# A change to a kernel

A Trainium2 kernel in Tile. Each change is traced through the code before it is run; then its result is given, and at the end why.

## The inputs

From the reference program:

~~~python
kernel_name = 'mk_decoder_preln_d1_seqx_r4_2af991'
~~~

The reference program's inputs, by name, type and shape:

~~~text
x: float32 [4, 512, 512]
ctx_2048: float32 [4, 64, 512]
L0_attn_Wq: float32 [2048, 512]
L0_attn_Wk: float32 [2048, 512]
L0_attn_Wv: float32 [2048, 512]
L0_attn_Wa: float32 [16, 512]
L0_attn_Wb: float32 [16, 512]
L0_attn_Wg: float32 [2048, 512]
L0_attn_Wo: float32 [512, 2048]
L0_attn_cw_q: float32 [2048, 4]
L0_attn_cb_q: float32 [2048]
L0_attn_cw_k: float32 [2048, 4]
L0_attn_cb_k: float32 [2048]
L0_attn_cw_v: float32 [2048, 4]
L0_attn_cb_v: float32 [2048]
L0_attn_A_log: float32 [16]
L0_attn_dt_bias: float32 [16]
L0_attn_norm_w: float32 [2048]
L0_xattn_Wq: float32 [512, 512]
L0_xattn_bq: float32 [512]
L0_xattn_Wkv: float32 [512, 1024]
L0_xattn_bkv: float32 [1024]
L0_xattn_Wp: float32 [512, 512]
L0_xattn_bp: float32 [512]
L0_ffn_ln1_w: float32 [512]
L0_ffn_ln2_w: float32 [512]
L0_ffn_wq: float32 [512, 2048]
L0_ffn_wk: float32 [512, 512]
L0_ffn_wv: float32 [512, 512]
L0_ffn_wo: float32 [2048, 512]
L0_ffn_qnorm_w: float32 [2048]
L0_ffn_knorm_w: float32 [512]
L0_ffn_router_w: float32 [512, 8]
L0_ffn_router_bias: float32 [8]
L0_ffn_wg: float32 [8, 512, 256]
L0_ffn_wu: float32 [8, 512, 256]
L0_ffn_wd: float32 [8, 256, 512]
~~~

## The kernel

This version passes the check below. Parts that the changes do not touch are left out, as marked.

~~~python
import itertools
from contextlib import ExitStack
import numpy as np
import concourse.bass as bass
import concourse.tile as tile
from concourse import mybir
from concourse._compat import with_exitstack
F32 = mybir.dt.float32
BF16 = mybir.dt.bfloat16
AF = mybir.ActivationFunctionType
ALU = mybir.AluOpType
AX = mybir.AxisListType
PSUM = bass.MemoryType.PSUM
DRAM = bass.MemoryType.DRAM
P = 128
B, S, D = 4, 512, 512
NT = B * S // P
TB = S // P
KD = D // P
H1 = 16
HG = 2
NHG = H1 // HG
VD = H1 * P
M = 256
H2, HD2 = 16, 32
MAGIC = 1.5 * 2.0**23
LN255 = float(np.log(255.0))
H3, KV3, RD = 16, 4, 64
# ... lines 29 to 35 stand in the diff
    r, c = np.arange(P)[:, None], np.arange(P)[None, :]
    t[:, C_ID] = r == c
    ta[:, C_UP] = r <= c
    ta[:, C_LO] = r > c
# ... lines 40 to 46 stand in the diff
    cos, sin = np.cos(ang), np.sin(ang)
    rope = np.concatenate([cos, cos, -sin, sin], axis=1).reshape(TB, P, P)
    t[:, C_ROPE : C_ROPE + TB] = rope.transpose(1, 0, 2)
    t[:, C_RANK, :NE] = np.arange(NE, 0, -1)
    t[:, C_RANK, NE : 2 * NE] = np.arange(NE) * B * S
# ... lines 52 to 55 left out
    n = NE * (B * S + P) // P
    rows = np.zeros((P, n, 2), np.float32)
    rows[:, :, 0] = B * S + (np.arange(P * n) % P).reshape(P, n)
    t[:, C_LIST:].reshape(P, -1)[:, : 2 * n] = rows.reshape(P, 2 * n)
    return ta, t
def row(ap, shape):
    return ap.partition_broadcast(shape[0])
@with_exitstack
def decoder(ctx: ExitStack, tc: tile.TileContext, a: dict, out: bass.AP):
# ... lines 65 to 67 left out
    const = ctx.enter_context(tc.tile_pool(name="const", bufs=1))
    tab = const.tile([P, C_LIST, P], F32, name="tab")
    nc.scalar.dma_start(tab[:, C_ID, :], a["tables"][:, C_ID, :])
    ident = tab[:, C_ID, :]
    ident_i = const.tile([P, P], BF16, name="ident_i")
    nc.vector.tensor_copy(ident_i, ident)
    x_sv = const.tile([P, KD], F32, name="x_sv")
    mhalf = const.tile([P, 64], F32, name="mhalf")
    nc.vector.memset(mhalf, -0.5)
    def over(ap, n):
        return ap.unsqueeze(1).to_broadcast([P, n, ap.shape[1]])
    def along(ap, n):
# ... lines 80 to 86 stand in the diff
        n = src.shape[1]
        mv = pool.tile([P, 4, 2], F32, name="ln_mv")
        for i in range(n):
            st = pool.tile([P, 6], F32, name="ln_st")
            nc.vector.bn_stats(st, src[:, i, :])
            nc.vector.bn_aggr(mv[:, i, :], st)
# ... lines 93 to 95 left out
        for i in range(n):
            nc.vector.tensor_scalar(dst[:, i, :], src[:, i, :], mv[:, i, 0:1], rs[:, i : i + 1], ALU.subtract, ALU.mult)
    def chain(*gs):
        for g in gs:
            yield from g
    steps = {"first_o": 3, "cross": 30, "qkv": 12, "rest_of": 4, "route": 10, "load": 26}
    steps.update((f"attention{c}", n) for c, n in enumerate((37, 41, 53, 57)))
    def weave(*streams):
        todo = []
        for n, stream in enumerate(streams):
            stream = list(stream)
            todo.append([stream[0][0], n, 0, stream])
        while todo:
            t = min(todo, key=lambda t: t[:2])
            _, length, g, kind = t[3][0]
# ... lines 111 to 123 left out
        for _ in range(n):
            yield
    def run(*gs):
        for g in gs:
            for _ in g:
                pass
# ... lines 130 to 132 left out
    def turns(*gs):
        gs = [(g, n) for g, n in gs if g is not None]
        while gs:
# ... lines 136 to 139 left out
            gs = left
            yield
    dram = ctx.enter_context(tc.tile_pool(name="dram", bufs=1, space=DRAM))
# ... lines 143 to 146 left out
    def transposed(src, pool, name, bufs=2):
        kind, eye = (F32, ident) if src.dtype == F32 else (BF16, ident_i)
        tp = p_b.tile([P, KD, P], kind, name="pb")
        for kd in range(KD):
# ... lines 151 to 154 left out
    def levels(dst, src, s, n, width, pool, by=1.0):
# ... lines 156 to 166 left out
    x_kT_d, x_val_d = dram.tile([P, 3, KD, M], BF16, name="x_kT_d"), dram.tile([P, 2, D], BF16, name="x_val_d")
    ao = ctx.enter_context(tc.tile_pool(name="a_o", bufs=2))
# ... lines 169 to 182 left out
        pq = p_b.tile([P, D], F32, name="pb")
        for kd in range(KD):
# ... lines 185 to 195 left out
    def back(i):
# ... lines 197 to 199 left out
        def scores(g0, r0, out):
            ps = [p_b.tile([P, 2, M], F32, name="pb") for _ in range(2)]
# ... lines 202 to 224 left out
            tp = p_b.tile([P, 2, 2, 2, P], BF16, name="pb")
# ... lines 226 to 233 left out
        def weighted(g0, eTs):
            both_ = wz.tile([P, 2, 2, P], F32, name="x_by", bufs=1)
            wide, by = both_[:, 0], both_[:, 1]
# ... lines 237 to 239 left out
            ts = p_b.tile([P, 2, P], F32, name="pb")
# ... lines 241 to 243 left out
            pa = p_b.tile([P, 2, P], F32, name="pb")
# ... lines 245 to 252 left out
        for u in range(5):
# ... lines 254 to 263 left out
            if u > 0:
                yield from turned(es.pop(0), eTs)
            if u in (2, 4):
                yield from weighted(u - 2, eTs)
                eTs.clear()
        pw = p_b.tile([P, D], F32, name="pb")
        for kd in range(KD):
            nc.tensor.matmul(pw, aT[:, kd, :], wpj[:, kd, :], start=kd == 0, stop=kd == KD - 1)
# ... lines 272 to 277 left out
    with ExitStack() as st:
        keep = st.enter_context(tc.tile_pool(name="a_keep", bufs=1))
        seq = st.enter_context(tc.tile_pool(name="a_seq", bufs=2))
        live = st.enter_context(tc.tile_pool(name="a_live", bufs=6))
        w2 = st.enter_context(tc.tile_pool(name="a_2", bufs=2))
        small = st.enter_context(tc.tile_pool(name="a_small", bufs=4))
        second = st.enter_context(ExitStack())
        s2 = second.enter_context(tc.tile_pool(name="a_s2", bufs=1))
# ... lines 286 to 296 stand in the diff
        cb = pp[:, 192:240].rearrange("p (m h) -> p m h", m=3)
        nw = pp[:, 240:256]
        wab = keep.tile([P, KD, 32], F32, name="wab")
        nc.scalar.dma_start(wab, a["a_wab"])
        fold = keep.tile([P, 32], F32, name="fold")
        dtb = keep.tile([P, H1], F32, name="dtb")
        nc.scalar.dma_start(dtb, row(a["a_dt"], [P, H1]))
        alog = keep.tile([P, H1], F32, name="alog")
        nc.scalar.dma_start(alog, row(a["a_alog"], [P, H1]))
        CH = 129 * P
        BLK = 32 * P + 32
        SLOTS = 3
        at_d = [dram.tile([HG * TB, CH], F32, name=f"at_d{n}") for n in range(SLOTS)]
# ... lines 310 to 315 stand in the diff
            for t in inv_d:
                for d in t:
                    nc.sync.dma_start(d.rearrange("c (p x) -> p c x", p=P), over(zero, HG * TB))
        NB, CG = HG * TB * 4, 32 // GRP
        elim = [s2.tile([2 * GRP * NB] + s, F32, name=n) for n, s in (("iA", [32, 32]), ("iT", [32, CG]), ("iW", [(16 // GRP + 1) * 16]))]
        Yd = [keep.tile([P, TB, 64], F32, name=f"Y{n}") for n in range(2)]
# ... lines 322 to 328 left out
        def chunks(t):
            return t.rearrange("p c j -> p (c j)")
        def scale(dst, src, by, p):
            for c in range(TB):
                nc.scalar.activation(dst[:, c, :], src[:, c, :], AF.Identity, scale=by[:, p * TB + c : p * TB + c + 1])
        def behind(engine):
            return tc.issue_after(next(i for i in reversed(nc.cur_bb.bb.instructions) if i.engine == engine))
        for n in range(3):
            nc.vector.tensor_tensor(fold, ident[:, 0:32] if n == 0 else fold, ident[:, (n + 1) * 32 : (n + 2) * 32], ALU.add)
        seqs = {}
        def prologue(b):
            x = []
            def load(c):
                t = ao.tile([P, D], F32, name="xa", bufs=4) if b == 0 and c > 1 else ao.tile([P, D], F32, name="x_in", bufs=2)
                nc.sync.dma_start(t, x_t[:, b * TB + c, :])
                x.append(t)
            for c in range(TB if b == 0 else 2):
                load(c)
# ... lines 347 to 349 left out
            for g in norms_of[: TB if b == 0 else 1]:
                next(g)
            if b:
                yield
            for c in range(TB):
                t = x[c]
                run(norms_of[c])
                if b:
                    yield
                    if c + 1 < TB:
# ... lines 360 to 366 stand in the diff
                    nc.tensor.transpose(tp[:, kd, :], t[:, kd * P : (kd + 1) * P], ident)
                nc.scalar.copy(xnT[:, :, c * P : (c + 1) * P], tp)
                if b > 0 and c + 2 < TB:
                    load(c + 2)
                    norms_of.append(layernorm(x[c + 2].unsqueeze(1), x[c + 2].unsqueeze(1), small))
                yield
            parts = p_b.tile([P, S], F32, name="pb")
            for kd in range(KD):
                nc.tensor.matmul(parts[kd * 32 : (kd + 1) * 32, :], wab[:, kd, :], xnT[:, kd, :], start=True, stop=True)
            quarters = w2.tile([P, S], F32, name="cv", bufs=5)
            nc.scalar.copy(quarters, parts)
            yield
# ... lines 379 to 385 stand in the diff
            nc.vector.scalar_tensor_tensor(y, g_a, -1.0, g_a, ALU.mult, ALU.min)
            nc.scalar.activation(y, y, AF.Exp)
            yield
            nc.vector.tensor_scalar(w, y, 2.0, None, ALU.add)
            nc.vector.reciprocal(w, w)
# ... lines 391 to 399 left out
            nc.vector.scalar_tensor_tensor(y, g_a, 0.0, y, ALU.max, ALU.add)
            nc.vector.scalar_tensor_tensor(y, y, -1.0, along(alog, TB), ALU.mult, ALU.mult)
            nc.vector.tensor_scalar(lg, y, -200.0, None, ALU.max)
            yield
            lgf = lg.rearrange("p h i -> p (h i)")
            pg = p_b.tile([P, 3, H1 * TB], F32, name="pb")
            for n, m in enumerate((C_UP, C_LO, C_ONE)):
# ... lines 407 to 413 left out
            nc.vector.tensor_scalar(z, z, MAGIC, MAGIC, ALU.add, ALU.subtract)
# ... lines 415 to 422 left out
            n2 = small.tile([P, H1, TB], mybir.dt.int32, name="n2", bufs=1)
# ... lines 424 to 427 left out
            tp = p_b.tile([H1 * TB, 2, P], F32, name="pb")
            nc.tensor.transpose(tp[:, 0, :], w.rearrange("p h i -> p (h i)"), ident)
            nc.tensor.transpose(tp[:, 1, :], gam.rearrange("p h i -> p (h i)"), ident)
            gr = w2.tile([P, TB * 64], F32, name="Y6").rearrange("p (n t) -> p n t", n=2)[0 : H1 * TB]
            nc.scalar.copy(gr, tp)
            nc.gpsimd.memset(gr[:, 0, 0:1], 0.0)
            for n in range(2):
# ... lines 435 to 448 stand in the diff
            pj = p_b.tile([P, S], F32, name="pb")
            for kd in range(KD):
                nc.tensor.matmul(pj, wt[:, kd, p * P : (p + 1) * P], xnT[:, kd, :], start=kd == 0, stop=kd == KD - 1)
                if kd == 1:
                    yield
            if m == 3:
                nc.scalar.activation(dst, pj, AF.Silu)
                yield
                return
            ac = w2.tile([P, S], F32, name="cv", bufs=5)
            nc.scalar.activation(ac, pj, AF.Identity, bias=cb[:, m, h : h + 1], scale=cw[:, m, h, 3:4])
            yield
            for j in range(1, 4):
                nc.vector.scalar_tensor_tensor(ac[:, j:], pj[:, : S - j], cw[:, m, h, 3 - j : 4 - j], ac[:, j:], ALU.mult, ALU.add)
                if j == 2:
# ... lines 464 to 488 stand in the diff
                    nc.tensor.transpose(tp[:, c, :], kT[p][:, c * P : (c + 1) * P], ident)
                t = s1.tile([P, TB, P], F32, name="ktok")
                nc.scalar.copy(t, tp)
                kt.append(t)
                for c in range(TB):
                    nc.scalar.activation(tp[:, c, :], tp[:, c, :], AF.Square, accum_out=ss[:, p * TB + c : p * TB + c + 1])
                yield
            rk, ee, ke = (small.tile([P, HG * TB], F32, name=n, bufs=2) for n in ("rk", "ee", "ke"))
            nr = small.tile([P, HG * TB], F32, name="nr", bufs=4)
# ... lines 498 to 500 left out
            nc.gpsimd.tensor_tensor(ee, rk, rk, ALU.mult)
            nc.gpsimd.tensor_tensor(ee, ee, flat(beta), ALU.mult)
            nc.gpsimd.tensor_tensor(ke, ee, flat(gend), ALU.mult)
            nc.gpsimd.tensor_tensor(nr, ss, rk, ALU.mult)
# ... lines 505 to 511 stand in the diff
            for p in range(HG):
                scale(em[p], em[p], ee, p)
                pk = p_b.tile([P, TB, P], F32, name="pb")
                for c in range(TB):
                    k_ = kT[p][:, c * P : (c + 1) * P]
                    nc.tensor.matmul(pk[:, c, :], k_, k_, start=True, stop=True)
                at = live.tile([P, TB, P], F32, name="at", bufs=4)
                ats.append(at)
                nc.vector.scalar_tensor_tensor(at, pk, -1.0, em[p], ALU.mult, ALU.mult)
                nc.sync.dma_start(squares(at_d[m % SLOTS][p * TB : (p + 1) * TB]), at)
# ... lines 522 to 558 stand in the diff
                    nc.tensor.matmul(pss[c * 32 : (c + 1) * 32, p, :], tab_a[:, C_ONE, 0:32], sq[p][:, c * P : (c + 1) * P], start=True, stop=True)
            sr = small.tile([P, HG, P], F32, name="sr", bufs=1)
            nc.scalar.copy(sr, pss)
            rq = small.tile([P, HG * TB], F32, name="rq", bufs=2)
# ... lines 563 to 573 stand in the diff
            A, T, W = (t[m % 2 * nb : (m % 2 + 1) * nb] for t in elim)
            nc.sync.dma_start(T.rearrange("p t j -> p (t j)"), a["a_tables"][0:nb, C_INV:N_TAB_A, :].rearrange("p a b -> p (a b)"))
            for g in range(GRP):
                nc.sync.dma_start(A[g * NB : (g + 1) * NB], blocks(at_d[m % SLOTS]))
            inverses[m] = (A, T, W, ats)
        def stage2_inverse(m):
            nb = GRP * NB
            A, T, W, ats = inverses.pop(m)
            eng = nc.vector if m < 2 else nc.gpsimd
            for i in range(31):
                n, w = 31 - i, i // GRP + 1
                u = W[:, : n * w].rearrange("p (a b) -> p a b", a=n)
                eng.tensor_tensor(u, A[:, i, i + 1 :].unsqueeze(2).to_broadcast([nb, n, w]), T[:, i, :w].unsqueeze(1).to_broadcast([nb, n, w]), ALU.mult)
                eng.tensor_tensor(T[:, i + 1 :, :w], T[:, i + 1 :, :w], u, ALU.add)
                yield i
            dT, dX = inv_d[m % 2]
            with behind(mybir.EngineType.SP):
                for g in range(GRP):
                    nc.sync.dma_start(blocks(dT)[:, :, g * CG : (g + 1) * CG], T[g * NB : (g + 1) * NB])
                eng.tensor_copy(A[:, 0:CG, :], T.rearrange("p t j -> p j t"))
                for g in range(GRP):
                    nc.sync.dma_start(blocks(dX).rearrange("n (c g) t -> n g c t", g=GRP)[:, g], A[g * NB : (g + 1) * NB, 0:CG, :])
            yield 31
            t = w2.tile([P, HG * TB, P], F32, name="T", bufs=1)
            x = w2.tile([P, HG * TB, P], F32, name="X", bufs=2)
# ... lines 599 to 604 left out
        def inversions(m, turn):
            n, loaded, left = 0, 0, True
            while left or turn:
                for _ in range(1 if m else 1 + n % 2):
                    left = left and next(begun[m + 1], None) is not None
                n += 1
                loaded += m + 2 in inverses
                if turn and loaded > 4:
                    next(begun.setdefault(m + 2, stage2_inverse(m + 2)), None)
                yield
            begun.setdefault(m + 2, stage2_inverse(m + 2))
# ... lines 616 to 643 stand in the diff
        def grouped(t):
            return t.rearrange("p c (b k g) -> p (c b) g k", g=GRP, k=CG)
        def plain(t, by):
            return t.rearrange("p c (b x y) -> p (c b) x y", x=32 // by, y=by)
        def odd(t):
            return t.rearrange("p (b o j) -> p b o j", o=2, j=32)[:, :, 1, :]
        outs = {}
        def stage3(m):
            b, hg = divmod(m, NHG)
            xnT, beta, gam, ngam, gend, gall = seqs[b]
            kT, kd_, qg, pt, _, _ = keys.pop(m)
            Ts, Xs, ats = joined.pop(m)
            v_, gs = pairs.pop(m)
# ... lines 657 to 659 left out
            py = p_b.tile([P, TB, 32], F32, name="pb")
# ... lines 661 to 668 left out
            px = p_b.tile([P, TB, 96], F32, name="pb")
# ... lines 670 to 680 left out
            py = p_b.tile([P, TB, 64], F32, name="pb")
# ... lines 682 to 684 left out
            for p in range(HG):
                y = w2.tile([P, TB, 64], F32, name="Y6")
                nc.scalar.copy(plain(y[64:128], GRP), natural(py[half[1 - p]]))
                Y6.append(y)
            yield
            px = p_b.tile([P, TB, 64], F32, name="pb")
# ... lines 691 to 693 left out
            for p in range(HG):
                nc.scalar.copy(Xs[p][0:64, :, 64:128], px[half[p]])
            yield
            t = w2.tile([P, HG, S], F32, name="rrow", bufs=1)
            nc.sync.dma_start(chunks(t), r_d[m % SLOTS].rearrange("c t -> (c t)").partition_broadcast(P))
# ... lines 699 to 701 left out
            for c in range(TB):
                cs = slice(c * P, (c + 1) * P)
                rs = []
                for p in range(HG):
                    h = hg * HG + p
# ... lines 707 to 713 stand in the diff
                    rs.append(r)
                if c:
# ... lines 716 to 722 stand in the diff
                    us.append(u)
                yield
                nst = list(st_)
# ... lines 726 to 732 stand in the diff
                            nc.scalar.copy(s_, pn)
                        else:
                            nc.vector.scalar_tensor_tensor(s_, st_[p], gall[:, h, c : c + 1], pn, ALU.mult, ALU.add)
                        nst[p] = s_
                for p in range(HG):
                    nc.tensor.matmul(po[p][:, c, :], us[p], pt[p][:, c, :], start=True, stop=c == 0)
                    if c > 0:
                        nc.tensor.matmul(po[p][:, c, :], st_[p], qg[p][:, cs], start=False, stop=True)
                st_ = nst
                if 0 < c <= HG:
                    nc.gpsimd.tensor_tensor(gs[c - 1], gs[c - 1], rb[c - 1], ALU.mult)
                yield
            og = []
            if hg == 0:
                sums[b] = ao.tile([P, S], F32, name="acc", bufs=1)
            for p in range(HG):
                o_ = ao.tile([P, S], F32, name="og", bufs=2)
                nc.vector.scalar_tensor_tensor(o_, chunks(po[p]), nw[:, hg * HG + p : hg * HG + p + 1], gs[p], ALU.mult, ALU.mult)
                og.append(o_)
            for p in range(HG):
                sq = w2.tile([P, S], F32, name="cv", bufs=5)
# ... lines 754 to 761 left out
        def output(m):
            b, hg = divmod(m, NHG)
            og = outs.pop(m)
            wot = ao.tile([P, HG, D], F32, name="wot", bufs=2)
            nc.sync.dma_start(wot, a["a_wo"][hg])
            xs = []
            def load(c):
                xs.append(ao.tile([P, D], F32, name="x_in", bufs=2))
                (nc.gpsimd if m == NP - 1 else nc.sync).dma_start(xs[c], x_t[:, b * TB + c, :])
# ... lines 771 to 774 left out
                pw = p_b.tile([P, D], F32, name="pb")
# ... lines 776 to 783 left out
            if hg == NHG - 1:
                yield from idle(2)
                pq = p_b.tile([P, TB], F32, name="pb")
# ... lines 787 to 792 left out
                for c in range(TB):
                    if c == 2:
                        yield from idle(2)
                    xr = xa[c]
                    nc.vector.scalar_tensor_tensor(xr, xr, rs[:, c : c + 1], xs[c], ALU.mult, ALU.add)
                    if c + 2 < TB:
                        load(c + 2)
                    (nc.gpsimd if m == NP - 1 else nc.sync).dma_start(x1d[b * TB + c], xr)
                    yield
        def prepare():
# ... lines 803 to 810 stand in the diff
            for kd in range(KD):
                nc.sync.dma_start(wv[kd // 2][:, kd % 2, :], a["b_wkv"][kd * P : (kd + 1) * P, D : 2 * D])
            temp = lambda: ao.tile([P, D], F32, name="xa", bufs=4)
            bk, bv = temp(), small.tile([P, KD], F32, name="x_bv", bufs=1)
            nc.sync.dma_start(bk, row(a["b_bk"], [P, D]))
            nc.sync.dma_start(bv, a["b_bv"])
            yield
            t = w2.tile([P, HG, S], F32, name="rrow", bufs=1)
            ctxT = [t[:, kt, :].rearrange("p (c k) -> p c k", c=KD) for kt in range(2)]
            for kt in range(2):
                tp = p_b.tile([P, KD, P], F32, name="pb")
                for kd in range(KD):
                    nc.tensor.transpose(tp[:, kd, :], ctx_[kt][:, kd * P : (kd + 1) * P], ident)
                nc.scalar.copy(ctxT[kt], tp)
                yield
            for kt in range(2):
                pk = p_b.tile([P, D], F32, name="pb")
                for kd in range(KD):
                    nc.tensor.matmul(pk, ctxT[kt][:, kd, :], wk[kd], start=kd == 0, stop=kd == KD - 1)
                k = temp()
                nc.vector.tensor_tensor(k, pk, bk, ALU.add)
# ... lines 832 to 837 left out
                tp = p_b.tile([P, KD, P], F32, name="pb")
# ... lines 839 to 846 left out
                nc.vector.tensor_tensor(low, t, pieces[:, 1, :], ALU.subtract)
                yield
                for j, piece in enumerate((pieces[:, 0, :], pieces[:, 1, :], low)):
                    nc.sync.dma_start(x_kT_d[:, j, :, kt * P : (kt + 1) * P], piece.rearrange("p (c k) -> p c k", c=KD))
            for c in range(KD):
                pv = p_b.tile([P, 2, P], F32, name="pb")
                for kt in range(2):
                    for kd in range(KD):
                        nc.tensor.matmul(pv[:, kt, :], wv[kd // 2][:, kd % 2, c * P : (c + 1) * P], ctxT[kt][:, kd, :], start=kd == 0, stop=kd == KD - 1)
                both_ = temp()
                v, vi = both_[:, 0:M], both_[:, M:].bitcast(BF16)[:, 0:M]
                nc.vector.tensor_scalar(v, chunks(pv), bv[:, c : c + 1], None, ALU.add)
                yield
                levels(vi, v, x_sv[:, c : c + 1], 1, M, small)
                yield
                tp = p_b.tile([P, 2, P], BF16, name="pb")
                for kt in range(2):
                    nc.tensor.transpose(tp[:, kt, :], vi[:, kt * P : (kt + 1) * P], ident_i)
                t = temp().bitcast(BF16)[:, 0:M]
                nc.scalar.copy(t, chunks(tp))
                yield
# ... lines 868 to 885 stand in the diff
                first.close()
                x_keep = top.enter_context(tc.tile_pool(name="x_keep", bufs=1, side="right", reuse_waits="tile"))
# ... lines 888 to 901 stand in the diff
                x_val = v_keep.tile([P, 2, D], BF16, name="x_val")
                nc.sync.dma_start(x_val, x_val_d)
                wz = top.enter_context(tc.tile_pool(name="b_v", bufs=2, side="right", reuse_waits="tile"))
                seam = chain(turns((fronts_of, 1), (back(0), 1)), back(1))
                rest.append((within(seam, turn), 2))
            if m + 2 < NP:
                if (m + 2) % NHG == 0:
                    assert (m + 2) // NHG in seqs
                rest.append((stage1(m + 2), 2))
            if m + 1 < NP:
                rest.append((stage2_values(m + 1), 1))
                rest.append((inversions(m, turn), 2))
            if (m + 4) % NHG == 0 and (m + 4) // NHG < B:
                coming = prologue((m + 4) // NHG)
                rest.append((within(coming, turn), 1))
            elif (m + 3) % NHG == 0 and (m + 3) // NHG < B:
                rest.append((coming, 1))
# ... lines 919 to 926 stand in the diff
    LISTS = NE * CAP + NE * P
    lists = dram.tile([LISTS, 2], F32, name="lists")
    nc.sync.dma_start(lists.rearrange("(p n) c -> p (n c)", p=P), a["tables"][:, C_LIST:N_TAB, :].rearrange("p a b -> p (a b)")[:, 0 : LISTS // P * 2])
    hd = dram.tile([CAP + P, D], F32, name="hd")
    acc = dram.tile([CAP + P, D], F32, name="acc")
    with ExitStack() as st:
        keep = st.enter_context(tc.tile_pool(name="b_keep", bufs=1, reuse_waits="tile"))
        small = st.enter_context(tc.tile_pool(name="b_small", bufs=4, reuse_waits="tile"))
        p_b = st.enter_context(tc.tile_pool(name="b_pb", bufs=6, space=PSUM, reuse_waits="tile"))
        p_1 = st.enter_context(tc.tile_pool(name="b_p1", bufs=1, space=PSUM, reuse_waits="tile"))
        wa = st.enter_context(tc.tile_pool(name="b_a", bufs=2, reuse_waits="tile"))
        mid = st.enter_context(ExitStack())
        wq_ = mid.enter_context(tc.tile_pool(name="b_q", bufs=2, reuse_waits="tile"))
        ln1 = rows(wq_, "ln1", "c_ln1", D)
        qw, kw = rows(wq_, "qw", "c_qn", H3 * P), rows(wq_, "kw", "c_kn", KV3 * P)
        ln2, rb = rows(keep, "ln2", "d_ln2", D), rows(keep, "rb", "d_rb", NE)
        rw = keep.tile([P, KD, NE], F32, name="rw")
        nc.sync.dma_start(rw, a["d_rw"].rearrange("(k p) e -> p k e", p=P))
        SC2 = 1.0 / P
        def rms(src, n, junk):
            ss = small.tile([P, 1], F32, name="rms_s")
            nc.scalar.activation(junk, src, AF.Square, accum_out=ss)
# ... lines 949 to 951 left out
        def rope(t, n, c):
            u = t.rearrange("p (h d) -> p h d", h=n)
            ang = tab[:, C_ROPE + c, :]
            t1 = wq_.tile([P, 4, RD], F32, name="rope_c")
# ... lines 956 to 978 left out
        RING = TB + 2
        kT = wa.tile([P, KV3, RING, P], F32, name="kT", bufs=1)
# ... lines 981 to 999 left out
        for _ in range(4):
# ... lines 1001 to 1009 left out
        def qkv(i):
# ... lines 1011 to 1013 left out
                pj = p_b.tile([P, D], F32, name="pb")
# ... lines 1015 to 1022 left out
                tp = p_b.tile([P, 4, P], F32, name="pb")
# ... lines 1024 to 1028 left out
            pk = project()
# ... lines 1030 to 1038 left out
            sq = small.tile([P, 4], F32, name="sq")
            before = None
            qT = []
            for g in range(4):
# ... lines 1043 to 1048 left out
                if before is not None:
                    qT.append(wa.tile([P, 4, P], F32, name="qT", bufs=6))
# ... lines 1051 to 1053 left out
            rq = small.tile([P, 1], F32, name="rq")
# ... lines 1055 to 1057 left out
            qT.append(wa.tile([P, 4, P], F32, name="qT", bufs=6))
# ... lines 1059 to 1061 left out
        def scores(i, g, out):
# ... lines 1063 to 1068 left out
            qT, rq = qs[i]
# ... lines 1070 to 1073 left out
            for n in range(0, 4, both):
                ps = p_b.tile([P, both, S // both], F32, name="pb")
# ... lines 1076 to 1090 left out
        def attention(i):
# ... lines 1092 to 1094 left out
            def values(g, e):
                po = p_1.tile([P, 4, P], F32, name="po")
                for k, val in enumerate(vals):
                    tp = p_b.tile([P, 4, P], F32, name="pb")
# ... lines 1099 to 1104 left out
                oTs.append(wa.tile([P, 4, P], F32, name="oT"))
# ... lines 1106 to 1163 left out
            pl = p_b.tile([P, NE], F32, name="pb")
# ... lines 1165 to 1186 left out
            pl = p_b.tile([P, n + 1, NE], F32, name="pb")
# ... lines 1188 to 1252 left out
            at = small.tile([P, 1], mybir.dt.int32, name="at", bufs=1)
# ... lines 1254 to 1272 left out
            pe = p_b.tile([P, 2, n], F32, name="pb")
# ... lines 1274 to 1284 left out
        def load_experts():
# ... lines 1286 to 1289 left out
            we = st.enter_context(tc.tile_pool(name="d_w", bufs=1, reuse_waits="tile"))
# ... lines 1291 to 1303 left out
        Q, X, W = 1.36, 3.1, 1.03
# ... lines 1305 to 1340 left out
        def expert_of(b):
            if b == -EARLY or b >= 0 and b % 11 == 0:
                who, n, m = (ahead[2], 0, EARLY) if b < 0 else (later[2], b, 11)
                _, vs = nc.values_load_multi_w_load_instructions(
# ... lines 1345 to 1356 left out
            tp = p_b.tile([P, KD, P], F32, name="pb")
# ... lines 1358 to 1364 left out
            pg = p_b.tile([P, 2, NI], F32, name="pb")
# ... lines 1366 to 1373 left out
            tp = p_b.tile([P, NI // P, P], F32, name="pb")
# ... lines 1375 to 1416 left out
def _layouts(i):
    def A(v):
        return np.ascontiguousarray(np.asarray(v))
    ta, t = _tables()
# ... lines 1421 to 1426 left out
    cw = np.stack([A(i[f"L0_attn_cw_{c}"]) for c in "qkv"]).reshape(3, H1, P, 4)
    cb = np.stack([A(i[f"L0_attn_cb_{c}"]) for c in "qkv"]).reshape(3, H1, P)
# ... lines 1429 to 1459 left out
~~~

## The check

Each version is built for the chip and then run in the instruction-level simulator with its race detector on. The run must end, and the outputs must be finite and agree with the reference within bounds. A version can fail by a data race, a semaphore race, a deadlock, NaN or inf, wrong values, a read of memory that it has not written, or a refusal by the build. The simulator fills memory that was never written with NaN and refuses most reads of bytes that still belong to an earlier tile. Tile gives a tile its slot at its first write; tiles of one tag take their slots in the order in which the code first writes them, while other ready work may be reordered; a deadlock over slots is found when the kernel is built.

## Change 1, to the kernel above

~~~diff
--- before.py
+++ after.py
@@ -29,7 +29,7 @@
 NE, NI = 8, 256
 MASKED = -3.0e38
 GRP = 2
-C_UP, C_LO, C_ONE, C_ID4, C_INV, N_TAB_A = 0, 1, 2, 3, 7, 7 + 8 // GRP
+C_UP, C_LO, C_ONE, C_INV, N_TAB_A = 0, 1, 2, 3, 3 + 8 // GRP
 C_ID, C_CAUSAL, C_ROPE, C_RANK, C_BEFORE, C_ONES, C_LIST, N_TAB = 0, 1, 2, 6, 7, 8, 9, 12
 def _tables():
     ta, t = np.zeros((P, N_TAB_A, P), np.float32), np.zeros((P, N_TAB, P), np.float32)
@@ -40,7 +40,6 @@
     ta[:, C_ONE] = 1.0
     eye = np.eye(32, dtype=np.float32).reshape(32, 32 // GRP, GRP).transpose(2, 0, 1)
     ta[: GRP * 32, C_INV : C_INV + 8 // GRP] = eye.repeat(32, axis=0).reshape(GRP * 32, 8 // GRP, P)
-    ta[:, C_ID4 : C_ID4 + 4] = (r == c)[:, None, :]
     t[:, C_CAUSAL] = np.where(c <= r, 0.0, MASKED)
     inv = (np.float32(1.0) / np.float32(1e6) ** (np.arange(0, RD, 2, dtype=np.float32) / np.float32(RD))).astype(np.float32)
     ang = (np.arange(S, dtype=np.float32)[:, None] * inv[None, :]).astype(np.float32)
@@ -80,7 +79,7 @@
         return ap.unsqueeze(2).to_broadcast([P, ap.shape[1], n])
     def rsqrt(dst, src, pool, add=0.0, mul=1.0):
         n = src.shape[1]
-        t = pool.tile([P, 64], F32, name="rsq")
+        t = pool.tile([P, 4], F32, name="rsq")
         nc.vector.tensor_scalar(t[:, :n], src, mul, add, ALU.mult, ALU.add)
         nc.gpsimd.tensor_tensor(dst, t[:, :n], mhalf[:, :n], ALU.pow)
     def layernorm(dst, src, pool):
@@ -286,11 +285,13 @@
         first = st.enter_context(ExitStack())
         s1 = first.enter_context(tc.tile_pool(name="a_s1", bufs=2))
         p_b = st.enter_context(tc.tile_pool(name="a_pb", bufs=4, space=PSUM))
-        p_s = st.enter_context(tc.tile_pool(name="a_ps", bufs=2, space=PSUM))
+        p_s = st.enter_context(tc.tile_pool(name="a_ps", bufs=1, space=PSUM))
         p_o = st.enter_context(tc.tile_pool(name="a_po", bufs=1, space=PSUM))
+        quarter_, half_ = p_s.tile([P, 4, P], F32, name="ps"), p_s.tile([P, 2, 2 * P], F32, name="ph")
+        quarter = itertools.cycle([quarter_[:, n, :] for n in range(4)])
+        half_of = itertools.cycle([half_[:, n, :] for n in range(2)])
         tab_a = keep.tile([P, C_INV, P], F32, name="tab_a")
         nc.scalar.dma_start(tab_a, a["a_tables"][:, 0:C_INV, :])
-        id4 = tab_a[:, C_ID4 : C_ID4 + 4, :].rearrange("p a b -> p (a b)")
         pp = keep.tile([P, 256], F32, name="pp")
         nc.scalar.dma_start(pp, a["a_chan"])
         cw = pp[:, 0:192].rearrange("p (m h j) -> p m h j", m=3, h=H1)
@@ -310,6 +311,7 @@
         inv_d = [[dram.tile([HG * TB, CH], F32, name=f"{k}_d{n}") for k in "tx"] for n in range(2)]
         g_d = dram.tile([B, 2, H1 * TB, P], F32, name="g_d")
         r_d = [dram.tile([HG * TB, P], F32, name=f"r_d{n}") for n in range(SLOTS)]
+        seven_d = dram.tile([NHG, 4, P, 7 * 2 * P], F32, name="seven_d")
         def clear():
             zero = ao.tile([P, S], F32, name="og", bufs=2)[:, 0 : CH // P]
             nc.gpsimd.memset(zero, 0.0)
@@ -360,7 +362,7 @@
                         next(norms_of[c + 1])
                     yield
                 if c == 0:
-                    xnT = s2.tile([P, KD, S], F32, name="xnT", bufs=2)
+                    xnT = (s2 if b % 2 else s1).tile([P, KD, S], F32, name="xnT", bufs=1)
                     seqs[b] = [xnT]
                 tp = p_b.tile([P, KD, P], F32, name="pb")
                 for kd in range(KD):
@@ -379,7 +381,8 @@
             pab = p_b.tile([P, TB, 32], F32, name="pb")
             for c in range(TB):
                 nc.tensor.matmul(pab[:, c, :], quarters[:, c * P : (c + 1) * P], fold, start=True, stop=True)
-            g_a, lg, beta, gam, ngam, gend, gall = (seq.tile([P, H1, TB], F32, name=n) for n in ("g_a", "lg", "beta", "gam", "ngam", "gend", "gall"))
+            g_a, lg = (seq.tile([P, H1, TB], F32, name=n, bufs=1) for n in ("g_a", "lg"))
+            beta, gam, ngam, gend, gall = (seq.tile([P, H1, TB], F32, name=n) for n in ("beta", "gam", "ngam", "gend", "gall"))
             nc.scalar.activation(beta, pab[:, :, 16:32].rearrange("p i h -> p h i"), AF.Sigmoid)
             nc.vector.tensor_tensor(g_a, pab[:, :, 0:16].rearrange("p i h -> p h i"), along(dtb, TB), ALU.add)
             y, z, w = (small.tile([P, H1, TB], F32, name=n, bufs=1) for n in ("sp_y", "sp_z", "sp_w"))
@@ -435,14 +438,132 @@
                 nc.sync.dma_start(g_d[b, n], gr[:, n, :])
             seqs[b] += [beta, gam, ngam, gend, gall]
             yield
+            if b:
+                yield from differences(b, xnT[:, 0:2, S // 2 :])
         sums = {}
-        weights = {}
-        def load_weights(m, *what, by=nc.sync):
-            for n in what:
-                if m < B * NHG:
-                    t = (s1 if n < 2 else s2).tile([P, KD, HG * P], F32, name=f"w{n}", bufs=1)
-                    by.dma_start(t, a["a_w"][m % NHG][:, n])
-                    weights[m, n] = t
+        moving = {}
+        def differences(b, t1):
+            xnT = seqs[b][0]
+            t = (s2 if b % 2 else s1).tile([P, 3, 2, S // 2], F32, name="xd", bufs=1)
+            b11, b12, b21, b22 = (xnT[:, 2 * k : 2 * k + 2, n * S // 2 : (n + 1) * S // 2] for k in range(2) for n in range(2))
+            for dst, x, y in ((t[:, 1], b22, b12), (t1, b12, b11), (t[:, 0], b22, t1), (t[:, 2], b21, t[:, 0])):
+                nc.gpsimd.tensor_tensor(dst, x, y, ALU.subtract)
+                yield
+            moving[b] = (b11, b21, t1, t[:, 2], t[:, 0], t[:, 1], b22)
+        weights, made = {}, set()
+        order = [(0, 1), (0, 0), (1, 1), (0, 2), (1, 0), (0, 3)]
+        for m in range(B * NHG):
+            order += [(m + 2, 1), (m + 1, 2), (m + 2, 0), (m + 1, 3)]
+        order = [u for u in order if u[0] < B * NHG]
+        stages = {"load": 0, "combine": 0, "keep": 0}
+        fresh = {}
+        def is_plain(m, n):
+            return m < (2 if n < 2 else 1)
+        def load(by=nc.sync):
+            if stages["load"] < len(order):
+                m, n = order[stages["load"]]
+                t = s2.tile([P, 7, 2, P], F32, name="w", bufs=3)
+                w = a["a_w"][m % NHG][:, n]
+                if is_plain(m, n):
+                    t = t.rearrange("p a b c -> p (a b c)")[:, 0 : KD * HG * P].rearrange("p (k c) -> p k c", k=KD)
+                    by.dma_start(t, w)
+                elif (m % NHG, n) in made:
+                    by.dma_start(t.rearrange("p a b c -> p (a b c)"), seven_d[m % NHG, n])
+                else:
+                    made.add((m % NHG, n))
+                    fresh[m, n] = t
+                    for p in range(HG):
+                        by.dma_start(t[:, 2 * p : 2 * p + 2].rearrange("p a b c -> p (a b) c"), w[:, :, p * P : (p + 1) * P])
+                weights[m, n] = t
+            stages["load"] += 1
+        def combine(eng):
+            u = order[stages["combine"]] if stages["combine"] < len(order) else None
+            if u in fresh:
+                a11, a12, s1_, a22, s2_, s3_, s4_ = (fresh[u][:, n] for n in range(7))
+                for dst, x, y, op in ((s3_, a11, s1_, ALU.subtract), (s1_, s1_, a22, ALU.add), (s2_, s1_, a11, ALU.subtract), (s4_, a12, s2_, ALU.subtract)):
+                    eng.tensor_tensor(dst, x, y, op)
+            stages["combine"] += 1
+        def keep_them():
+            u = order[stages["keep"]] if stages["keep"] < len(order) else None
+            if u in fresh:
+                nc.sync.dma_start(seven_d[u[0] % NHG, u[1]], fresh.pop(u).rearrange("p a b c -> p (a b c)"))
+            stages["keep"] += 1
+        def used(m, n):
+            i = order.index((m, n))
+            assert stages == {"load": i + 3, "combine": i + 2, "keep": i + 1}, (m, n, stages)
+            keep_them()
+            combine(nc.gpsimd if m < 3 else nc.vector)
+            load()
+        def seven(b, n, wt, dst):
+            x = moving[b]
+            A = p_b.tile([P, 2, S // 2], F32, name="pb")
+            C = next(half_of)
+            U, D_ = A[:, 0], A[:, 1]
+            def product(ps, k, v, fresh=True):
+                for kd in range(2):
+                    nc.tensor.matmul(ps, wt[:, k, kd, :], x[v][:, kd, :], start=fresh and kd == 0, stop=kd == 1)
+            def plus(o, l, r):
+                nc.vector.tensor_tensor(o, l, r, ALU.add)
+            c11, c12 = dst[0][:, 0 : S // 2], dst[0][:, S // 2 :]
+            c21, c22 = dst[1][:, 0 : S // 2], dst[1][:, S // 2 :]
+            product(U, 0, 0)
+            product(C, 2, 2)
+            nc.scalar.copy(c21, U)
+            yield
+            product(D_, 4, 4)
+            product(U, 1, 1, False)
+            plus(c12, c21, D_)
+            nc.scalar.copy(c11, U)
+            yield
+            product(D_, 5, 5)
+            plus(c21, c12, D_)
+            plus(c22, c21, C)
+            yield
+            product(U, 3, 3)
+            product(C, 6, 6, False)
+            plus(c21, c21, U)
+            plus(c12, c12, C)
+            yield
+        def convs(m, n, dst, between=None):
+            b, hg = divmod(m, NHG)
+            wt = weights.pop((m, n))
+            res = []
+            if is_plain(m, n):
+                for p in range(HG):
+                    if n == 3:
+                        dst.append(w2.tile([P, S], F32, name="gs", bufs=3))
+                    c = conv(b, hg, p, n, wt, None if n == 2 else dst[p])
+                    yield from itertools.islice(c, 2)
+                    if p and between:
+                        between()
+                    res.append((yield from c))
+                    if n < 3:
+                        yield
+                used(m, n)
+                return res
+            if n == 3:
+                tmp = [w2.tile([P, S], F32, name="cv", bufs=5) for _ in range(HG)]
+                yield from seven(b, n, wt, tmp)
+                used(m, n)
+                for p in range(HG):
+                    dst.append(w2.tile([P, S], F32, name="gs", bufs=3))
+                    nc.scalar.activation(dst[p], tmp[p], AF.Silu)
+                yield
+                return dst
+            yield from seven(b, n, wt, dst)
+            used(m, n)
+            for p in range(HG):
+                h = hg * HG + p
+                ac = w2.tile([P, S], F32, name="cv", bufs=5)
+                nc.scalar.activation(ac, dst[p], AF.Identity, bias=cb[:, n, h : h + 1], scale=cw[:, n, h, 3:4])
+                for j in range(1, 4):
+                    nc.vector.scalar_tensor_tensor(ac[:, j:], dst[p][:, : S - j], cw[:, n, h, 3 - j : 4 - j], ac[:, j:], ALU.mult, ALU.add)
+                yield
+                res.append(ac)
+            for p in range(HG):
+                nc.scalar.activation(res[p] if n == 2 else dst[p], res[p], AF.Silu)
+            yield
+            return res
         def conv(b, hg, p, m, wt, dst):
             h = hg * HG + p
             xnT = seqs[b][0]
@@ -464,25 +585,19 @@
                     yield
             nc.scalar.activation(ac if dst is None else dst, ac, AF.Silu)
             return ac
-        keys, pairs = {}, {}
+        keys, pairs, busy = {}, {}, []
         def stage1(m):
             b, hg = divmod(m, NHG)
             hh = slice(hg * HG, (hg + 1) * HG)
-            wk, wq = weights.pop((m, 1)), weights.pop((m, 0))
             def rows(n):
-                t = s1.tile([P, HG, S], F32, name=f"row{n}", bufs=1)
+                t = s1.tile([P, HG, S], F32, name="row", bufs=1)
                 nc.sync.dma_start(chunks(t), g_d[b, n, hg * HG * TB : (hg + 1) * HG * TB].rearrange("c t -> (c t)").partition_broadcast(P))
                 return [t[:, p, :] for p in range(HG)]
-            kT, kt = [], []
+            kT, kt = [live.tile([P, S], F32, name="kT") for _ in range(HG)], []
             ss = small.tile([P, HG * TB], F32, name="ss", bufs=2)
-            for p in range(HG):
-                t = live.tile([P, S], F32, name="kT")
-                yield from conv(b, hg, p, 1, wk, t)
-                kT.append(t)
-                yield
+            yield from convs(m, 1, kT)
             xnT, beta, gam, ngam, gend, gall = seqs[b]
             gb = rows(0)
-            load_weights(m + 1, 1)
             for p in range(HG):
                 tp = p_b.tile([P, TB, P], F32, name="pb")
                 for c in range(TB):
@@ -505,7 +620,8 @@
             em = []
             for p in range(HG):
                 e = s1.tile([P, TB, P], F32, name="em")
-                nc.vector.tensor_tensor_scan(chunks(e), gb[p], id4, 0.0, ALU.mult, ALU.add)
+                for c in range(TB):
+                    nc.vector.tensor_tensor_scan(e[:, c, :], gb[p][:, c * P : (c + 1) * P], ident, 0.0, ALU.mult, ALU.add)
                 em.append(e)
                 yield
             ats = []
@@ -522,37 +638,32 @@
                 yield
             load_blocks(m, ats)
             mb = rows(1)
-            qh, qg, pt, sq, kd_ = [], [], [], [], []
+            pt, sq, kd_ = [], [], []
+            qh = [live.tile([P, S], F32, name="qg", bufs=6) for _ in range(HG)]
+            def square(p):
+                t = w2.tile([P, S], F32, name="cv", bufs=5)
+                nc.scalar.activation(t, qh[p], AF.Square)
+                sq.append(t)
             def product(p):
                 pq = p_b.tile([P, TB, P], F32, name="pb")
                 for c in range(TB):
                     cs = slice(c * P, (c + 1) * P)
                     nc.tensor.matmul(pq[:, c, :], kT[p][:, cs], qh[p][:, cs], start=True, stop=True)
-                t = live.tile([P, TB, P], F32, name="pt", bufs=6)
+                t = live.tile([P, TB, P], F32, name="pt", bufs=5)
                 nc.vector.tensor_tensor(t, pq, em[p], ALU.mult)
                 pt.append(t)
+                nc.gpsimd.tensor_tensor(qh[p], qh[p], mb[p], ALU.mult)
             def decayed(p):
                 t = live.tile([P, TB, P], F32, name="kdec", bufs=4)
                 scale(t, kt[p], ke, p)
                 kd_.append(t)
-            for p in range(HG):
-                q = s1.tile([P, S], F32, name="qh")
-                c = conv(b, hg, p, 0, wq, q)
-                yield from itertools.islice(c, 2)
-                if p:
-                    product(0)
-                yield from c
-                qh.append(q)
-                g = live.tile([P, S], F32, name="qg", bufs=6)
-                nc.gpsimd.tensor_tensor(g, q, mb[p], ALU.mult)
-                qg.append(g)
-                t = w2.tile([P, S], F32, name="cv", bufs=5)
-                nc.scalar.activation(t, q, AF.Square)
-                sq.append(t)
-                yield
-            load_weights(m + 1, 0)
+            yield from convs(m, 0, qh)
+            square(0)
+            square(1)
+            yield
+            product(0)
+            yield
             decayed(0)
-            yield
             pss = p_b.tile([P, HG, P], F32, name="pb")
             for p in range(HG):
                 for c in range(TB):
@@ -563,11 +674,13 @@
             for p in range(HG):
                 nc.sync.dma_start(rq[p * P // HG : (p + 1) * P // HG, :], sr[:, p, :].rearrange("(c x) (n k) -> x c n k", x=32, k=HG * TB)[0])
             yield
+            while busy:
+                yield
             product(1)
             yield
             decayed(1)
             yield
-            keys[m] = (kT, kd_, qg, pt, nr, rq)
+            keys[m] = (kT, kd_, qh, pt, nr, rq)
         inverses, begun, joined = {}, {}, {}
         def load_blocks(m, ats):
             nb = GRP * NB
@@ -616,28 +729,20 @@
         def stage2_values(m):
             b, hg = divmod(m, NHG)
             nr, rq = keys[m][4:]
-            wv, wg = weights.pop((m, 2)), weights.pop((m, 3))
-            v_, gs = [], []
+            v_ = [w2.tile([P, TB, P], F32, name="vn", bufs=4) for _ in range(HG)]
+            ts = yield from convs(m, 2, [chunks(v) for v in v_])
             for p in range(HG):
-                t = yield from conv(b, hg, p, 2, wv, None)
-                yield
                 tp = p_b.tile([P, TB, P], F32, name="pb")
                 for c in range(TB):
-                    nc.tensor.transpose(tp[:, c, :], t[:, c * P : (c + 1) * P], ident)
-                v = w2.tile([P, TB, P], F32, name="vn", bufs=4)
-                nc.vector.tensor_tensor(v, tp, along(nr[:, p * TB : (p + 1) * TB], P), ALU.mult)
-                v_.append(v)
+                    nc.tensor.transpose(tp[:, c, :], ts[p][:, c * P : (c + 1) * P], ident)
+                nc.vector.tensor_tensor(v_[p], tp, along(nr[:, p * TB : (p + 1) * TB], P), ALU.mult)
                 if p == 0:
                     nc.gpsimd.tensor_scalar(rq, rq, 1e-24, None, ALU.max)
                     nc.gpsimd.tensor_tensor(rq, rq, mhalf[:, 0 : HG * TB], ALU.pow)
                     nc.sync.dma_start(r_d[m % SLOTS].rearrange("c t -> (c t)").rearrange("(n k) -> n k", k=HG * TB), rq)
                 yield
-            load_weights(m + 1, 2)
-            for p in range(HG):
-                g = w2.tile([P, S], F32, name="gs", bufs=3)
-                yield from conv(b, hg, p, 3, wg, g)
-                gs.append(g)
-            load_weights(m + 1, 3)
+            gs = []
+            yield from convs(m, 3, gs)
             pairs[m] = (v_, gs)
         def natural(t):
             return t.rearrange("p c (b g k) -> p (c b) k g", g=GRP, k=CG)
@@ -707,7 +812,7 @@
                     if c == 0:
                         rs.append(v_[p][:, 0, :])
                         continue
-                    pk = p_s.tile([P, P], F32, name="ps")
+                    pk = next(quarter)
                     nc.tensor.matmul(pk, kT[p][:, cs], st_[p], start=True, stop=True)
                     r = small.tile([P, P], F32, name="r", bufs=3)
                     nc.vector.scalar_tensor_tensor(r, pk, ngam[:, h, c : c + 1], v_[p][:, c, :], ALU.mult, ALU.add)
@@ -716,7 +821,7 @@
                     yield
                 us = []
                 for p in range(HG):
-                    pu = p_s.tile([P, P], F32, name="ps")
+                    pu = next(quarter)
                     nc.tensor.matmul(pu, Xs[p][:, c, :], rs[p], start=True, stop=True)
                     u = small.tile([P, P], F32, name="u", bufs=4)
                     nc.scalar.copy(u, pu)
@@ -726,7 +831,7 @@
                 for p in range(HG):
                     h = hg * HG + p
                     if c < TB - 1:
-                        pn = p_s.tile([P, P], F32, name="ps")
+                        pn = next(quarter)
                         nc.tensor.matmul(pn, kd_[p][:, c, :], us[p], start=True, stop=True)
                         s_ = small.tile([P, P], F32, name="state", bufs=4)
                         if c == 0:
@@ -803,8 +908,6 @@
             ctx_ = [ao.tile([P, D], F32, name="og", bufs=2) for _ in range(2)]
             for kt in range(2):
                 nc.sync.dma_start(ctx_[kt], a["ctx"][kt * P : (kt + 1) * P])
-            wk = [live.tile([P, S], F32, name="qg", bufs=6) for _ in range(2)]
-            wk += [chunks(live.tile([P, TB, P], F32, name="pt", bufs=6)) for _ in range(2)]
             for kd in range(KD):
                 nc.sync.dma_start(wk[kd], a["b_wkv"][kd * P : (kd + 1) * P, 0:D])
             wv = [ao.tile([P, HG, D], F32, name="wot", bufs=2) for _ in range(2)]
@@ -868,18 +971,24 @@
                 nc.sync.dma_start(x_val_d[:, :, c * P : (c + 1) * P], t.rearrange("p (k c) -> p k c", k=2))
         st.enter_context(tc.manual_schedule(engines={mybir.EngineType.Pool, mybir.EngineType.DVE, mybir.EngineType.Activation}))
         NP = B * NHG
-        load_weights(0, 1, 0, 2, 3, by=nc.scalar)
+        for _ in range(3):
+            load(nc.scalar)
+        for _ in range(2):
+            combine(nc.vector)
+        keep_them()
         start = prologue(0)
         next(start)
         clear()
         nc.sync.dma_start(tab[:, C_ID + 1 :, :], a["tables"][:, C_ID + 1 : C_LIST, :])
         nc.scalar.activation(alog, alog, AF.Exp)
         run(itertools.islice(start, TB + 1))
+        wk = [live.tile([P, S], F32, name=n) for n in ("qg", "qg", "kT", "kT")]
         pair0 = stage1(0)
         run(turns((start, 1), (itertools.islice(pair0, 2 * HG * 2), 1)))
         run(itertools.islice(pair0, 3 * HG + 1))
         run(turns((stage2_inverse(0), 2), (chain(pair0, turns((stage1(1), 2), (stage2_values(0), 1))), 1), (prepare(), 1)))
         begun[1] = stage2_inverse(1)
+        run(differences(0, s2.tile([P, KD, S], F32, name="xnT", bufs=1)[:, 0:2, 0 : S // 2]))
         for m in range(NP):
             rest, turn = [], [0]
             if m == NP - 2:
@@ -888,14 +997,14 @@
                 wq = x_keep.tile([P, KD, D], F32, name="wq")
                 nc.sync.dma_start(wq, a["b_wq"].rearrange("(k p) c -> p k c", p=P))
                 bq = rows(x_keep, "bq", "b_bq", D)
-                x_kT = x_keep.tile([P, 3, KD, M], BF16, name="x_kT")
-                nc.sync.dma_start(x_kT, x_kT_d)
                 wx = top.enter_context(tc.tile_pool(name="b_x", bufs=2, side="right", reuse_waits="tile"))
                 fronts_of = chain(idle(2), front(0), front(1))
                 rest.append((within(fronts_of, turn), 1))
             if m == NP - 1:
                 second.close()
                 v_keep = top.enter_context(tc.tile_pool(name="v_keep", bufs=1, side="right", reuse_waits="tile"))
+                x_kT = v_keep.tile([P, 3, KD, M], BF16, name="x_kT")
+                nc.sync.dma_start(x_kT, x_kT_d)
                 wpj = v_keep.tile([P, KD, D], F32, name="wpj")
                 nc.sync.dma_start(wpj, a["b_wp"].rearrange("(k p) c -> p k c", p=P))
                 bp = rows(v_keep, "bp", "b_bp", D)
@@ -919,8 +1028,10 @@
             if m:
                 rest.append((chain(idle(1), output(m - 1)), 1))
             rest = turns(*rest)
+            busy.append(m)
             for _ in stage3(m):
                 next(rest, None)
+            busy.clear()
             turn.clear()
             run(rest)
     CAP = B * S
~~~

### Trace

1. Hunks in order.
 - Constants: C_ID4 goes, C_INV becomes 3.
 - `rsq` narrows to [P, 4].
 - `p_s`: bufs=1 with two tiles, `ps` (four quarters) and `ph` (two halves).
 - `seven_d`: a new DRAM tile.
 - `xnT`: was s2 with bufs=2; now s2 for odd b and s1 for even b, bufs=1.
 - `g_a` and `lg`: bufs=1.
 - New functions: `differences`, `load`/`combine`/`keep_them`/`used`, `seven`, `convs`.
 - stage1: q is written straight into tag `qg`; the scan runs per chunk; a `busy` wait is added.
 - stage2_values uses `convs`.
 - stage3 takes quarters.
 - `wk` is allocated from tags kT and qg.
 - Just before the main loop, `differences(0, s2.tile(... name="xnT", bufs=1)...)` is added.
 - `x_kT` moves to `v_keep`.

2. Constants. C_INV = 3 and N_TAB_A = 3 + 4 = 7, so `tab_a` holds tables 0 to 2 and the printed users are C_UP, C_LO and C_ONE. `id4` had one printed user, the scan. Now each 128-column chunk scans against `ident` from initial 0.0. The old identity had a 1 at each chunk's first row and column; for partition r, the old scan carried a value past a chunk end until the multiplier zeroed it. `gr[:, 0, 0:1]` is memset to 0 at every chunk's start, so the old carry was also zero. Equal result.

3. `rsq` at width 4. Callers are partly left out; the printed [P, HG*TB] = [P, 8] powers use `mhalf` directly. The printed lines show no wider use.

4. PSUM. `pb` 4 banks, `ps` 1, `ph` 1: six, as 4 + 2 before. `ps` quarters are 512 B each, written with start=True, and `pk`, `pu` and `pn` are each one matmul, so cleared bits do no harm there. Same-bank accesses by two engines are serialized by Tile.

5. Weight order. `order` begins (0,1),(0,0),(1,1),(0,2),(1,0),(0,3). The setup gives load=3, combine=2, keep=1, which is what `used` asserts at i=0. Each `used` advances all three by one, so trip i=1 asserts 4, 3, 2. Tag `w` has three slots; the fourth load follows the first unit's last matmul in the code. The counts agree, provided the weave uses units in that order; `turns` is partly left out.

6. `seven`, bits of bank A. `A = p_b.tile([P, 2, S // 2], F32)` is 2 × 256 × 4 = 2048 B, one bank, with U in bytes 0–1023 and D_ in 1024–2047. Trip one: `product(U, 0, 0)` starts with start=True and sets U's bits; `nc.scalar.copy(c21, U)`. Then `product(D_, 4, 4)` issues a start=True matmul. Then `product(U, 1, 1, False)` has start=False at kd=0. Does U still hold its set bits? The Trainium skill's PSUM page says a first matmul clears the bits of the whole 2 KiB bank on the quadrants it writes. So U's bits are clear, the kd=0 matmul overwrites, and kd=1 adds. `c11` becomes product 1 alone, without product 0. That loses half of the contraction for the first 256 tokens of head 0. Finite but wrong values, if the program runs.

7. `C`, half of `ph`. product 2 starts, product 6 continues with start=False. Another `seven` starting in the other half between them would clear its bits; stage1 and stage2_values do run interleaved by `turns`. Possible, and secondary to step 6.

8. `xnT` slots. Does one slot per pool suffice? Batch 0 takes s1, batch 1 s2, batch 2 s1, batch 3 s2. NHG = 8, so batch 0 covers m = 0..7. At loop trip m the code runs stage1(m+2) and stage2_values(m+1). Batch 0's last units (7,2) and (7,3) therefore run at trip m=6. Batch 2's prologue begins at m=12 ((12+4)%8==0), well after; s1 is free by then.

9. The other s2 user. Before the loop: `run(differences(0, s2.tile([P, KD, S], F32, name="xnT", bufs=1)[:, 0:2, 0 : S // 2]))`. Its GpSimd write takes the sole slot of tag `xnT` in s2. `moving[0] = (b11, b21, t1, ...)` keeps it as entry 2, and `product(C, 2, 2)` reads it in every `seven(0, n, ...)`: first for m=2 (is_plain covers m<2 for n<2, and m<1 otherwise), last in (7,3) at trip 6.

10. When does batch 1 want that slot? `if (m + 4) % NHG == 0` gives m=4: `coming = prologue(1)`; at m=5 the `(m + 3) % NHG == 0` branch appends it again, and `run(rest)` drains it. At m=6 `assert (m + 2) // NHG in seqs` and stage1(8) need it done. Could `within` postpone it beyond trip 5? No, trip 5 drains it. So `nc.scalar.copy(xnT[:, :, c * P : ...], tp)` for c=0, b=1, the first write of the new s2 `xnT`, is traced in trip 4 or 5, before (7,2) and (7,3) read the old tile in trip 6.

11. Can that write wait safely? The old tile is freed only after all its readers, among them (7,3)'s matmuls. `manual_schedule` names Activation, so the batch 1 copy stands ahead of every later Activation instruction. (7,3)'s seven needs a `pb` tile; `pb` tiles are first written in code order over four slots, and the many before it are evacuated by Activation copies and by work depending on them, such as prologue(1)'s own `quarters` copy. Those stand behind the blocked copy. The copy waits for (7,3)'s matmul, and that matmul waits for Activation: a cycle. Before the change, bufs=2 and no scratch tile left room.

12. Other places. `wk` from kT and qg is written in `prepare`, after stage1(0)'s first writes of kT. `busy` is cleared before `run(rest)`, so its loop ends. `seven_d` is written by `keep_them` at the first unit of each (hg, n) and read a batch later through a DRAM tile that Tile tracks.

13. Two faults stand. The s2 `xnT` slot cycle is certain on every order allowed by the in-order Activation queue, and is found while the kernel is built. The cleared bits of U would yield wrong values only in a run. The forecast is a slot deadlock at the build.

Verdict before the run: it deadlocks (chance of passing: 5 in 100).

### Result

The version deadlocked.

~~~text
DeadlockException: Deadlock detected!
Tile w_3589 (needed by I-3590, InstDMACopy from kernel.py::476) is waiting for a slot of tag 'w' (without tag= or offset=, a tile's tag is its name) of pool 'a_s2' (bufs=3); all of that tag's slots are held by w_3147, w_3310, w_3425.
Tile wot_5081 (needed by I-5082, InstDMACopy from kernel.py::871) is waiting for a slot of tag 'wot' (without tag= or offset=, a tile's tag is its name) of pool 'a_o' (bufs=2); all of that tag's slots are held by wot_3927, wot_4531.
Tile xnT_3483 (needed by I-3489, InstTensorCopy from kernel.py::370) is waiting for a slot of tag 'xnT' (without tag= or offset=, a tile's tag is its name) of pool 'a_s2' (bufs=1); all of that tag's slots are held by xnT_971.
Tile x_in_3620 (needed by I-3621, InstDMACopy from kernel.py::345) is waiting for a slot of tag 'x_in' (without tag= or offset=, a tile's tag is its name) of pool 'a_o' (bufs=2); all of that tag's slots are held by x_in_3241, x_in_3490.
Tile row_3995 (needed by I-3996, InstDMACopy from kernel.py::594) is waiting for a slot of tag 'row' (without tag= or offset=, a tile's tag is its name) of pool 'a_s1' (bufs=1); all of that tag's slots are held by row_3513.
Tile rrow_4024 (needed by I-4025, InstDMACopy from kernel.py::803) is waiting for a slot of tag 'rrow' (without tag= or offset=, a tile's tag is its name) of pool 'a_2' (bufs=1); all of that tag's slots are held by rrow_3384.
If the tiles on a line above must be live at the same time, raise bufs= for their tag or give some of them another tag.
  line 1568, in kernel: nc = _program(arrays)
  line 1562, in _program: with tile.TileContext(nc) as tc:
~~~

## Trying a fix

Steps 9 to 11 found it: xnT_3483, needed by I-3489, is batch 1's tile; xnT_971 is batch 0's scratch, which batch 0's finished plain units make needless. Steps 6 and 7 name the cleared bits of `U` and `C`, mended here too.

~~~diff
--- before.py
+++ after.py
@@ -511,6 +511,6 @@
             nc.scalar.copy(c21, U)
             yield
+            product(U, 1, 1, False)
             product(D_, 4, 4)
-            product(U, 1, 1, False)
             plus(c12, c21, D_)
             nc.scalar.copy(c11, U)
@@ -519,7 +519,8 @@
             plus(c21, c12, D_)
             plus(c22, c21, C)
+            plus(c12, c12, C)
             yield
             product(U, 3, 3)
-            product(C, 6, 6, False)
+            product(C, 6, 6)
             plus(c21, c21, U)
             plus(c12, c12, C)
@@ -989,5 +990,5 @@
         run(turns((stage2_inverse(0), 2), (chain(pair0, turns((stage1(1), 2), (stage2_values(0), 1))), 1), (prepare(), 1)))
         begun[1] = stage2_inverse(1)
-        run(differences(0, s2.tile([P, KD, S], F32, name="xnT", bufs=1)[:, 0:2, 0 : S // 2]))
+        run(differences(0, seqs[0][0][:, 0:2, S // 2 :]))
         for m in range(NP):
             rest, turn = [], [0]
~~~

Batch 0 now overwrites `b12` in place, as later batches do, after its plain units; the s2 slot stays free for batch 1. `U` gets product 1 before `D_` clears the bank, and `C` is added twice by DVE, so no sum rests on bits across a yield. No tile or bank is added. The remaining risk is another slot cycle hidden in later trips, or in the other waiting tags, which look like consequences. Chance of passing: 72 in 100.

The patched version stopped with an error in the simulator.

~~~text
RuntimeError: I-1006: start=False matmul into pb_1000 outside an open accumulation group in that PSUM bank (none started, already stopped, or the data belongs to another group): missing start=True?
~~~

### A second try, on top of the first

The build now ends, so the slot cycle is gone, but the first patch fell short for `U`. The tile is pb_1000, and I-1006 fits the first `seven`: two matmuls of `product(U, 0, 0)`, two of `product(C, 2, 2)`, the copy to `c21`, then `product(U, 1, 1, False)`. `product` passes stop=kd == 1, so product 0 has already stopped its group when the start=False matmul comes; set bits alone do not satisfy the simulator. The change's own line asks for this continuation. The repair here forms the sum outside PSUM. `c21` still holds product 0 until `plus(c21, c12, D_)` a segment later, so `U` gets a fresh product 1 and DVE adds the two into `c11`. Leaving the group open would have the copy read an unfinished group. `product(C, 6, 6)` is already fresh.

~~~diff
--- before.py
+++ after.py
@@ -511,8 +511,8 @@
             nc.scalar.copy(c21, U)
             yield
-            product(U, 1, 1, False)
+            product(U, 1, 1)
             product(D_, 4, 4)
             plus(c12, c21, D_)
-            nc.scalar.copy(c11, U)
+            plus(c11, c21, U)
             yield
             product(D_, 5, 5)
~~~

Every product in `seven` now opens with start=True and closes with stop at kd=1, so no matmul continues a closed group. `c11` becomes product 0 plus product 1, read before `c21` is overwritten, with both steps on DVE in code order; each sum has one PSUM input. The copy leaves Activation and one add joins Vector, which could shift slot order slightly. The main risk is a later fault that the simulator stopped short of, such as values or races. Chance of passing: 80 in 100.

The patched version passed the check.

The run confirms the whole patch under the check, not its hunks singly; it was not run on a chip. It cures the slot cycle and the cleared bits, and gives up summing products 0 and 1, and 2 and 6, in PSUM. The first forecast's "no sum rests on bits across a yield" was false: `U` held product 0 across a `yield`. `product` keeps a `fresh` argument that no call sets any more.

## Why change 1 failed

The rules come from the code: tag `xnT` has one slot in `s2`, and `manual_schedule` keeps the Activation order. Batch 1's first `xnT` copy precedes Activation work that the scratch's remaining readers need. Unit (7,3) must take a `w` slot from (8,1), (7,2) or (8,0); the two units of m=8 read batch 1's `xnT`, and (7,2) reaches `product(U, 1, 1, False)` only after Activation's copy out of `U`. So the slot is not released. The other waits listed are likely consequences. Before the change two `xnT` slots and no scratch protected these lines.

The second fault is in `seven`. By the Trainium skill's PSUM page, a first matmul clears the bits of the whole bank on its quadrants, and the next matmul without that flag overwrites where the bit is clear. For this kernel's matmuls the simulator also refuses start=False outside an open accumulation group in that PSUM bank, even with the bits set. By the same page the end of a group changes no bits, so in the first try's order a chip would have added product 1 to product 0; for `U` the second try only meets the simulator's rule on groups. Before the change, `conv` summed each projection in one group, in a `pb` bank of its own.

On a chip. The build stops while the instructions are being ordered, so no program exists and nothing reaches a chip.

The trace in hindsight. The forecast was right, and steps 9 to 11 decided it.
Step 2, "a 1 at each chunk's first row and column": `id4` had its 1 in column r for partition r; the closing still holds through the memset.
Step 12, "at the first unit of each (hg, n)": a plain unit is never in `fresh` and stores nothing, so for the pairs whose first unit is plain `seven_d` is written only at batch 1's unit.
Step 11's route through `pb` slots is a guess: the message lists no `pb` wait. Steps 5 and 10 leaned on left-out lines of `turns` and `within`.
Step 13, "wrong values only in a run": the first try's run shows that the simulator refuses a start=False matmul after a stopped group, so it would likely have refused these lines before any values were compared. The lost sum that step 6 describes was not itself run.

To carry over. When a tag is cut to one slot and a scratch tile borrows that tag, list the scratch's last reader and the next tile's first writer; if an engine with kept order must issue the writer first, check whether those readers depend on it. When a PSUM sum is split over time, check what else starts a group in that bank in between, and whether its own group has already stopped.
